# A change to a kernel

A Trainium2 kernel in raw Bass. Each change is traced through the code before it is run; then its result is given, and at the end why.

## The inputs

From the reference program:

~~~python
kernel_name = 'mk_adj_ffn_d1_adj_r2_c8e84a'
_drawn_inputs = setup_inputs
def setup_inputs(seed: int=0):
    np.random.seed(seed)
    _w = jnp.asarray
    def _rec_inputs():
        import jax
        import jax.numpy as jnp
        _gk = jax.random.key(seed)
        x = -0.0002928 + 1 * jax.random.normal(jax.random.fold_in(_gk, 1), (32, 256, 128), jnp.float32)
        _w = (1.0 + jnp.arange(256, dtype=jnp.float32)) ** (-0.5)
        _w = _w / _w.mean()
        _pij = jnp.clip(0.015625 * _w[:, None] * _w[None, :], 0.0, 1.0)
        _a = jax.random.uniform(jax.random.fold_in(_gk, 2), (32, 256, 256)) < _pij
        adj = _a.astype(jnp.int32)
        return (x, adj)
    x, adj = _rec_inputs()
    def _L0_gnn_setup():
        import jax, jax.numpy as jnp
        import numpy as np
        B, N, DIN, DOUT = (16, 512, 128, 128)
        NEG_SLOPE = 0.2
        key = jax.random.key(seed)
        k1, k2, k3, k4 = jax.random.split(key, 4)
        h = jax.random.normal(k1, (B, N, DIN), dtype=jnp.float32)
        adj_mask = jax.random.randint(k2, (B, N, N), 0, 2, dtype=jnp.int32)
        W = jax.random.normal(k3, (DOUT, DIN), dtype=jnp.float32) * (1.0 / np.sqrt(DIN))
        a = jax.random.normal(k4, (2 * DOUT,), dtype=jnp.float32) * (1.0 / np.sqrt(2 * DOUT))
        return {'h': h, 'adj_mask': adj_mask, 'W': W, 'a': a}
    _L0_gnn_all = _L0_gnn_setup()
    _L0_gnn_in = {k: v for k, v in _L0_gnn_all.items() if k in ('W', 'a')}
    del _L0_gnn_all
    def _L0_ffn_setup():
        import jax, jax.numpy as jnp
        import numpy as np
        TOP_K = 2
        LN_EPS = 1e-05
        key = jax.random.key(seed)
        ks = jax.random.split(key, 8)
        B, S, D, E, H = (16, 512, 128, 8, 512)
        x = jax.random.normal(ks[0], (B, S, D), dtype=jnp.float32)
        Wr = jax.random.normal(ks[1], (D, E), dtype=jnp.float32) * 0.1
        br = jnp.zeros((E,), dtype=jnp.float32)
        ln_g = jnp.ones((E, D), dtype=jnp.float32)
        ln_b = jnp.zeros((E, D), dtype=jnp.float32)
        W1 = jax.random.normal(ks[2], (E, D, H), dtype=jnp.float32) * (1.0 / np.sqrt(D))
        b1 = jnp.zeros((E, H), dtype=jnp.float32)
        W2 = jax.random.normal(ks[3], (E, H, D), dtype=jnp.float32) * (1.0 / np.sqrt(H))
        b2 = jnp.zeros((E, D), dtype=jnp.float32)
        return {'x': x, 'Wr': Wr, 'br': br, 'ln_g': ln_g, 'ln_b': ln_b, 'W1': W1, 'b1': b1, 'W2': W2, 'b2': b2}
    _L0_ffn_all = _L0_ffn_setup()
    _L0_ffn_in = {k: v for k, v in _L0_ffn_all.items() if k in ('Wr', 'br', 'ln_g', 'ln_b', 'W1', 'b1', 'W2', 'b2')}
    del _L0_ffn_all
    return {'x': x, 'adj': adj, 'L0_gnn_W': _L0_gnn_in['W'], 'L0_gnn_a': _L0_gnn_in['a'], 'L0_ffn_Wr': _L0_ffn_in['Wr'], 'L0_ffn_br': _L0_ffn_in['br'], 'L0_ffn_ln_g': _L0_ffn_in['ln_g'], 'L0_ffn_ln_b': _L0_ffn_in['ln_b'], 'L0_ffn_W1': _L0_ffn_in['W1'], 'L0_ffn_b1': _L0_ffn_in['b1'], 'L0_ffn_W2': _L0_ffn_in['W2'], 'L0_ffn_b2': _L0_ffn_in['b2']}
def setup_inputs(seed=0):
    import zlib
    import numpy as np
    out = dict(_drawn_inputs(seed))
    spreads = {'L0_ffn_br': (0.0, 0.1),
     'L0_ffn_ln_g': (1.0, 0.2),
     'L0_ffn_ln_b': (0.0, 0.1),
     'L0_ffn_b1': (0.0, 0.1),
     'L0_ffn_b2': (0.0, 0.1)}
    factors = {}
    for name, (base, spread) in spreads.items():
        noise = np.random.default_rng([zlib.crc32(name.encode()), seed]).standard_normal(out[name].shape)
        drawn = base * np.exp(spread * noise) if base else spread * noise
        out[name] = jnp.asarray(drawn.astype(out[name].dtype))
    for name, factor in factors.items():
        out[name] = (out[name] * factor).astype(out[name].dtype)
    return out
~~~

## The kernel

This version passes the check below. Parts that the changes do not touch are left out, as marked.

~~~python
from contextlib import ExitStack
import concourse.bass as bass
from concourse import mybir
F32 = mybir.dt.float32
BF16 = mybir.dt.bfloat16
I32 = mybir.dt.int32
U32 = mybir.dt.uint32
ALU = mybir.AluOpType
ACT = mybir.ActivationFunctionType
AX_X = mybir.AxisListType.X
P = 128
EPS = 1e-5
SLOPE = 0.2
MASKED = -1e36
FLOOR = -1e31
TINY = 1e-30
TOPK = 2
class Chain:
    def __init__(self, engine, s, name, n, per_pass):
        self.engine, self.sem, self.name, self.base, self.per_pass, self.k = engine, s[name], name, n * per_pass, per_pass, 0
    def mark(self, ins):
        self.k += 1
        ins.then_inc(self.sem, 1)
    def wait(self):
        self.engine.wait_ge(self.sem, self.base + self.k)
    def waits(self):
        return self.name, self.base + self.k
    def step(self, ins):
        self.mark(ins)
        yield
        self.wait()
    def close(self):
        assert self.k == self.per_pass, (self.k, self.per_pass)
def weave(*stages):
    stages = [g for g in stages if g is not None]
    while stages:
        for g in list(stages):
            if next(g, stages) is stages:
                stages.remove(g)
class Step:
    def __init__(self, n, slots):
        self.n, self.i, self.u, self.known = n, n // slots, n % slots, True
    @staticmethod
    def of_loop(i, u, slots):
        st = Step(0, slots)
        st.i, st.u, st.known = i + u // slots, u % slots, False
        st.n = slots * i + u
        return st
    def late(self, k):
        return bool(not self.known or self.n >= k)
def gat_moe(nc, x, adj, gat_w, gat_a, wr, br, ln_g, ln_b, w1, b1, w2, b2, out):
    B, N, D = x.shape
    E, _, H = w1.shape
    assert D == P and N == 2 * P and E == 8 and H % P == 0
    HC = H // P
    GS = 2
    TS = GS * N // P
    STEPS = B // GS
    TOK = B * N
    NT = TOK // P
    W = N
    PEELED = 4
    SLOTS2 = 4
    SLOTS3 = 4
    CONSTS = 14
    assert STEPS % 2 == 0 and STEPS > PEELED
    SLOTS = 256
    SC = SLOTS // P
    PB = 512 // SLOTS
    TILES = TOK * TOPK // SLOTS + E
    REGION = TOK + SLOTS
    SPARE = E * REGION
    SPARE_ROWS = E * SLOTS
    ROW = D + 4
    DEST, WGT = D, D + 1
    assert TILES % SLOTS2 == 0
    NP = HC + 3
    WCOLS = H + HC * D + NP
    G_COL = H + HC * D
    B_COL, B1_COL, B2_COL = G_COL + 1, G_COL + 2, G_COL + 2 + HC
    rows_dram = nc.dram_tensor("rows_by_expert", [SPARE + SPARE_ROWS, ROW], F32, kind="Internal").ap()
    y_dram = nc.dram_tensor("weighted_expert_rows", [TOK * TOPK, D], F32, kind="Internal").ap()
    x_t = x.rearrange("b (c p) d -> p (b c) d", p=P)
    adj_t = adj.rearrange("b (c p) j -> p (b c) j", p=P)
    out_t = out.rearrange("b (c p) d -> p (b c) d", p=P)
    y_t = y_dram.rearrange("(t p k) d -> p t (k d)", p=P, k=TOPK)
    with ExitStack() as ctx:
        def sb(name, shape, dt=F32):
            return ctx.enter_context(nc.sbuf_tensor(name, shape, dt))
        def sem(name):
            return ctx.enter_context(nc.semaphore(name))
        bank = [ctx.enter_context(nc.psum_tensor(f"bank{i}", [P, 512], F32)) for i in range(4)]
        pair = ctx.enter_context(nc.psum_tensor("pair", [P, 2, 512], F32))
        hid_a = ctx.enter_context(nc.psum_tensor("hid_a", [P, 2, 512], F32))
        ps_hnT, ps_ej, ps_O, ps_xtT = bank[0], bank[1], bank[2], bank[3]
        ps_Wh = pair[:, :, 0:2 * (D + 1)].rearrange("p b (t c) -> p b t c", c=D + 1)
        ps_PT = hid_a
        ps_logit = bank[3][:, 0:TS * E].rearrange("p (t e) -> p t e", e=E)
        ps_rank = hid_a[:, 1, 0:TS * E].rearrange("p (t e) -> p t e", e=E)
        ps_count = bank[0][:, 0:E]
# ... lines 101 to 103 left out
        ps_y = bank[2]
        ident = sb("ident", [P, P])
        before = sb("before", [P, P], BF16)
        ones_bf = sb("ones_bf", [P, P], BF16)
# ... lines 108 to 115 left out
        wa2_rep = sb("wa2_rep", [P, P])
        wr_sb = sb("wr_sb", [P, E])
        br_sb = sb("br_sb", [P, E])
        prow = sb("prow", [E, NP * P])
# ... lines 120 to 129 left out
        hnT = sb("hnT", [P, TS * P])
        Wh = sb("Wh", [P, 2, TS, D + 1])
        sc = sb("sc", [P, 2, TS, W])
        smax = sb("smax", [P, 2, TS])
# ... lines 134 to 141 left out
        PT = sb("PT", [P, GS, 2, W])
# ... lines 143 to 146 left out
        rstd2 = sb("rstd2", [P, 2, 2, TS])
        xt = sb("xt", [P, TS, D])
        xtT = sb("xtT", [P, TS * P])
        pay = sb("pay", [P, 2, TS, TOPK, ROW])
        logit = sb("logit", [P, 2, TS, E])
        top = sb("top", [P, 2, TOPK, TS])
        cand = sb("cand", [P, 2, TS, E])
        first = sb("first", [P, 2, TS])
        pick = sb("pick", [P, 2, TS, TOPK, E])
        both = sb("both", [P, 2, TS, E], BF16)
        both_sum = sb("both_sum", [P, E])
        seen = sb("seen", [P, E])
        seen_bf = sb("seen_bf", [P, 2, E], BF16)
        slot_of = sb("slot_of", [P, 2, TS, E])
        chosen = sb("chosen", [P, 2, TS, TOPK, E])
        pos = sb("pos", [P, 2, TS, TOPK], I32)
        dlt = sb("dlt", [P, 2, TS])
        ew = sb("ew", [P, 2, TS])
        wden = sb("wden", [P, 2, TS])
        dest = sb("dest", [P, TS, TOPK])
        cnt = sb("cnt", [1, E])
        cnt_up = sb("cnt_up", [1, E], I32)
# ... lines 169 to 190 left out
        s = {n: sem(n) for n in (
            "small_loaded", "wall_loaded", "spare_filled", "consts", "wT_ready", "wT_copied", "wa_ready", "wa_copied",
            "prow_T", "prow_copied", "pads_made",
            "x_loaded0", "x_loaded1", "adj_loaded0", "adj_loaded1",
            "mneg_made", "hn_made", "hnT_ready", "hnT_copied", "ej_ready", "wh_ready", "wh_copied",
            "scores_made", "bias_made", "exps_made", "p_made", "pT0_ready", "pT1_ready", "pT0_copied", "pT1_copied",
            "O_ready", "x1_made", "xt_made", "xn_made", "xn_copied", "xtT_ready", "xtT_copied", "logits_ready",
            "logits_read", "gap_made", "ew_made", "both_made", "rank_ready", "rank_read", "pos_made", "weights_made",
            "dest_made", "dest_next", "scattered0", "scattered1", "dve_a1", "dve_a2", "dve_b1", "dve_b2", "dve_c1", "dve_c2",
            "count_ready", "shift2_made", "res_out2", "res_out3", "ypair_in2", "ypair_in3", "dve_plan", "plan_made", "pads_written",
            "rows_in0", "rows_in1", "rows_in2", "rows_in3", "wexp_in0", "wexp_in1", "wexp_in2", "wexp_in3",
            "meta_made", "var1_made", "var2_made", "rstd1_made", "rstd2_made", "seen_final", "wa2_made", "xT_ready", "xeT_made", "hid_ready", "gelu_made",
            "yT_ready", "yT_made", "y_ready", "yw_made", "y_out0", "y_out1", "y_out2", "y_out3",
            "ypair_in0", "ypair_in1", "osum_made", "res_made", "res_out0", "res_out1")}
        count_regs = {}
        def wait_apart(engine, *waits):
            counts = []
            for j, (name, v) in enumerate(waits):
                if not isinstance(v, int):
                    key = (engine.engine, j)
                    if key not in count_regs:
                        count_regs[key] = engine.alloc_register(f"count{j}")
                    engine.reg_mov(count_regs[key], v)
                    v = engine.snap(count_regs[key])
                counts.append((name, v))
            engine.wait_ge(s["consts"], CONSTS)
            for name, v in counts:
                engine.wait_ge(s[name], v)
        def walk_part1(engine, run):
            for n in range(PEELED):
                run(*(Step(n - k, 2) if n >= k else None for k in range(4)))
            with engine.Fori(PEELED // 2, STEPS // 2) as i:
                for u in range(2):
                    run(*(Step.of_loop(i, u - k, 2) for k in range(4)))
            for n in range(STEPS, STEPS + 3):
                run(*(Step(n - k, 2) if n - k < STEPS else None for k in range(4)))
        def walk_part2(engine, run):
            for n in range(2 * SLOTS2):
                run(*(Step(n - k, SLOTS2) if n >= k else None for k in range(4)))
            with engine.Fori(2, TILES // SLOTS2) as i:
                for u in range(SLOTS2):
                    run(*(Step.of_loop(i, u - k, SLOTS2) for k in range(4)))
            for n in range(TILES, TILES + 3):
                run(*(Step(n - k, SLOTS2) if n - k < TILES else None for k in range(4)))
        block = ctx.enter_context(nc.Block())
        @block.sync
        def _(sp):
            sp.dma_start(gatw_sb[:, :], gat_w).then_inc(s["small_loaded"], 16)
            with nc.allow_non_contiguous_dma(reason="256 numbers"):
                sp.dma_start(gata_sb[:, :], gat_a.rearrange("(k p) -> p k", p=P)).then_inc(s["small_loaded"], 16)
            sp.dma_start(wr_sb[:, :], wr).then_inc(s["small_loaded"], 16)
            sp.dma_start(br_sb[:, :], br.partition_broadcast(P)).then_inc(s["small_loaded"], 16)
            sp.dma_start(prow[:, 0:P], ln_g).then_inc(s["small_loaded"], 16)
# ... lines 244 to 246 left out
            def load_step(st):
                if st.late(2):
                    sp.wait_ge(s["var1_made"], st.n - 1)
                sp.dma_start(xall[:, bass.ds(TS * st.n, TS), :], x_t[:, bass.ds(TS * st.n, TS), :])\
                  .then_inc(s[f"x_loaded{st.u}"], 16)
                if st.late(2):
                    sp.wait_ge(s["mneg_made"], st.n - 1)
                sp.dma_start(adj_sb[:, st.u], adj_t[:, bass.ds(TS * st.n, TS), :]).then_inc(s[f"adj_loaded{st.u}"], 16)
# ... lines 255 to 263 left out
            def store_pads(first_row, done):
                sp.dma_start(rows_dram[bass.ds(first_row, SLOTS), :].rearrange("(p c) r -> p c r", c=SC),
                             pad_rows[:, :, :]).then_inc(s[done], 16)
# ... lines 267 to 272 left out
            for u in range(2):
                sp.wait_ge(s[f"scattered{u}"], 16 * TS * TOPK * (STEPS // 2))
            sp.wait_ge(s["spare_filled"], 16 * E)
            sp.wait_ge(s["pads_written"], 16 * E)
# ... lines 277 to 297 left out
            def load_pair(st):
                if st.late(SLOTS3):
                    sp.wait_ge(s["res_made"], st.n - (SLOTS3 - 1))
                sp.dma_start(ypair[:, st.u], y_t[:, bass.ds(TS * st.n, TS), :]).then_inc(s[f"ypair_in{st.u}"], 16)
# ... lines 302 to 307 left out
        def _(pool):
            done = 0
            def built(ins):
                nonlocal done
                done += 1
                ins.then_inc(s["consts"], 1)
                pool.wait_ge(s["consts"], done)
            built(pool.memset(ident[:, :], 0.0))
            built(pool.affine_select(out=ident[:, :], in_=ident[:, :], compare_op=ALU.not_equal, fill=1.0,
                                     base=0, pattern=[[-1, P]], channel_multiplier=1))
            built(pool.memset(ones_bf[:, :], 1.0))
# ... lines 319 to 324 left out
            built(pool.tensor_copy(iota_t[:, :], count_i[0:1, 0:TILES]))
            built(pool.iota(count_i[:, 0:TS * TOPK], pattern=[[P * TOPK, TS], [1, TOPK]], base=0,
                            channel_multiplier=TOPK))
            built(pool.tensor_copy(dest[:, :, :], count_i[:, 0:TS * TOPK].rearrange("p (t k) -> p t k", k=TOPK)))
            built(pool.memset(seen[:, :], 0.0))
            built(pool.memset(nhalf[:, :, :], -0.5))
            built(pool.memset(pay[:, :, :, :, :], 0.0))
            assert done == CONSTS
            pool.memset(pad_rows[:, :, :], 0.0).then_inc(s["pads_made"], 1)
            pool.wait_ge(s["pads_made"], 1)
            pool.memset(pad_rows[:, :, DEST:DEST + 1].bitcast(I32), TOK * TOPK).then_inc(s["pads_made"], 1)
            def root1(st):
                wait_apart(pool, ("var1_made", st.n + 1))
                pool.tensor_tensor(rstd1[:, st.u], var1[:, st.u], nhalf[:, 0], ALU.pow).then_inc(s["rstd1_made"], 1)
            def root2(st):
                wait_apart(pool, ("var2_made", st.n + 1))
                pool.tensor_tensor(rstd2[:, st.u], var2[:, st.u], nhalf[:, :, :], ALU.pow)\
                    .then_inc(s["rstd2_made"], 1)
            def address(st):
                if st.late(2):
                    wait_apart(pool, (f"scattered{st.u}", 16 * TS * TOPK * st.i))
                pool.tensor_copy(pay[:, st.u, :, :, DEST].bitcast(I32), dest[:, :, :]).then_inc(s["dest_made"], 1)
                wait_apart(pool, ("dest_made", st.n + 1))
                pool.tensor_scalar(dest[:, :, :], dest[:, :, :], float(TS * P * TOPK), None, ALU.add)\
                    .then_inc(s["dest_next"], 1)
                wait_apart(pool, ("dest_next", st.n + 1), ("xn_copied", st.n + 1), ("xn_made", st.n + 1),
                           ("pos_made", st.n + 1), ("weights_made", st.n + 1))
            def send(st, tiles):
                for t in tiles:
                    for k in range(TOPK):
                        pool.indirect_dma_start(
                            out=rows_dram[:, :],
                            out_offset=bass.IndirectOffsetOnAxis(ap=pos[:, st.u, t, k:k + 1], axis=0),
                            in_=pay[:, st.u, t, k, :], in_offset=None).then_inc(s[f"scattered{st.u}"], 16)
            def run(a, b, c, d):
                if a:
                    root1(a)
                if d:
                    send(d, range(TS // 2, TS))
                if c:
                    address(c)
                    send(c, range(TS // 2))
                if b:
                    root2(b)
            walk_part1(pool, run)
            def send_y(r):
                wait_apart(pool, ("yw_made", r.n + 1))
                for c in range(SC):
                    pool.indirect_dma_start(
                        out=y_dram[:, :],
                        out_offset=bass.IndirectOffsetOnAxis(ap=goes_to[:, r.u, c:c + 1], axis=0),
                        in_=yw[:, r.u, c, :], in_offset=None,
                        bounds_check=TOK * TOPK - 1, oob_is_err=False).then_inc(s[f"y_out{r.u}"], 16)
            walk_part2(pool, lambda r0, r1, r2, r3: r3 and send_y(r3))
        @block.scalar
        def _(act):
            act.wait_ge(s["wT_ready"], 1)
            act.copy(wcat[:, 0:D], ps_hnT[:, 0:D]).then_inc(s["wT_copied"], 1)
            def exps(a, tiles):
                for t in tiles:
                    act.activation(ex_hi[:, a.u, t], sc[:, a.u, t], ACT.Exp, bias=bias_hi[:, a.u, t:t + 1])
                    last = act.activation(ex_lo[:, a.u, t], sc[:, a.u, t], ACT.Exp,
                                          bias=bias_lo[:, a.u, t:t + 1], scale=SLOPE)
                last.then_inc(s["exps_made"], 1)
            def normed(b, which, to):
                for t in range(TS):
                    last = act.activation(to[:, t], xall[:, bass.ds(TS * b.n + t, 1), :].rearrange("p a d -> p (a d)"),
                                          ACT.Identity, bias=shift2[:, b.u, which, t:t + 1],
                                          scale=rstd2[:, b.u, which, t:t + 1])
                return last
            def run(a, b, c, d):
                if b:
                    for g in range(GS):
                        act.wait_ge(s[f"pT{g}_ready"], b.n + 1)
                        if b.late(1):
                            act.wait_ge(s["O_ready"], b.n)
                        act.copy(PT[:, g].rearrange("p j i -> p (j i)"), ps_PT[:, g, :]).then_inc(s[f"pT{g}_copied"], 1)
                if c:
                    act.wait_ge(s["gap_made"], c.n + 1)
                    act.activation(ew[:, c.u], dlt[:, c.u], ACT.Exp).then_inc(s["ew_made"], 1)
                if a:
                    act.wait_ge(s["hnT_ready"], a.n + 1)
                    if a.late(1):
                        act.wait_ge(s["wh_ready"], a.n)
                    act.copy(hnT[:, :], ps_hnT[:, :]).then_inc(s["hnT_copied"], 1)
                    act.wait_ge(s["wh_ready"], a.n + 1)
                    if a.late(2):
                        act.wait_ge(s["O_ready"], a.n - 1)
                        act.wait_ge(s["bias_made"], a.n - 1)
                    act.copy(Wh[:, a.u].rearrange("p (b t) c -> p b (t c)", b=2),
                             pair[:, :, 0:2 * (D + 1)]).then_inc(s["wh_copied"], 1)
                    act.wait_ge(s["bias_made"], a.n + 1)
                    act.wait_ge(s["scores_made"], a.n + 1)
                    if a.late(2):
                        act.wait_ge(s["pT1_ready"], a.n - 1)
                        act.wait_ge(s["p_made"], GS * (a.n - 1))
                    exps(a, range(TS // 2))
                if b:
                    wait_apart(act, ("shift2_made", b.n + 1), ("rstd2_made", b.n + 1),
                               *[("xtT_ready", b.n)] * b.late(1))
                    normed(b, 0, xt).then_inc(s["xt_made"], 1)
                if a:
                    exps(a, range(TS // 2, TS))
                if b:
                    act.wait_ge(s["xtT_ready"], b.n + 1)
                    if b.late(1):
                        act.wait_ge(s["logits_ready"], b.n)
                    act.copy(xtT[:, :], ps_xtT[:, :]).then_inc(s["xtT_copied"], 1)
                    if b.late(2):
                        wait_apart(act, (f"scattered{b.u}", 16 * TS * TOPK * b.i))
                    normed(b, 1, pay[:, b.u, :, 0, 0:D]).then_inc(s["xn_made"], 1)
                    act.wait_ge(s["xn_made"], b.n + 1)
                    act.copy(pay[:, b.u, :, 1, 0:D], pay[:, b.u, :, 0, 0:D]).then_inc(s["xn_copied"], 1)
            walk_part1(act, run)
            def gelu(r):
                act.wait_ge(s[f"wexp_in{r.u}"], 16 * (r.i + 1))
                if r.late(2):
                    act.wait_ge(s["yT_ready"], r.n - 1)
                for c in range(HC):
                    if c % PB == 0:
                        act.wait_ge(s["hid_ready"], HC // PB * r.n + c // PB + 1)
                    act.activation(hidT[:, r.u % 2, c], ps_hid[r.u % 2][:, c // PB, bass.ts(c % PB, SLOTS)], ACT.Gelu,
                                   bias=wexp[:, r.u, B1_COL + c:B1_COL + c + 1]).then_inc(s["gelu_made"], 1)
            walk_part2(act, lambda r0, r1, r2, r3: r1 and gelu(r1))
            def store_out(st):
                act.wait_ge(s["res_made"], st.n + 1)
                act.dma_start(out_t[:, bass.ds(TS * st.n, TS), :], res[:, st.u]).then_inc(s[f"res_out{st.u}"], 16)
            for n in range(SLOTS3):
                store_out(Step(n, SLOTS3))
            with act.Fori(1, STEPS // SLOTS3) as i:
                for u in range(SLOTS3):
                    store_out(Step.of_loop(i, u, SLOTS3))
            for u in range(SLOTS3):
                act.wait_ge(s[f"res_out{u}"], 16 * (STEPS // SLOTS3))
        @block.tensor
        def _(pe):
            pe.wait_ge(s["consts"], CONSTS)
            pe.wait_ge(s["small_loaded"], 16 * 8)
            pe.transpose(ps_hnT[:, 0:D], gatw_sb[:, :], ident[:, :]).then_inc(s["wT_ready"], 1)
            pe.matmul(ps_ej[:, 0:2], gatw_sb[:, :], gata_sb[:, :], start=True, stop=True).then_inc(s["wa_ready"], 1)
            for c in range(NP):
                last = pe.transpose(ps_O[:, bass.ts(c, E)], prow[:, bass.ts(c, P)], ident[0:E, 0:E])
            last.then_inc(s["prow_T"], 1)
            pe.wait_ge(s["wT_copied"], 1)
            pe.wait_ge(s["wa_copied"], 1)
            pe.wait_ge(s["prow_copied"], 1)
            def rank(st):
                pe.wait_ge(s["both_made"], st.n + 1)
                pe.wait_ge(s["pT1_copied"], min(st.n + 2, STEPS) if st.known else st.n + 2)
                pe.matmul(ps_rank, before[:, :], both[:, st.u], start=True, stop=False)
                for t in range(TS - 1):
                    pe.matmul(ps_rank[:, t + 1:TS], ones_bf[:, :],
                              both[:, st.u, t].unsqueeze(1).to_broadcast([P, TS - 1 - t, E]), start=False, stop=False)
                pe.matmul(ps_rank, ones_bf[:, :], seen_bf[:, st.u].unsqueeze(1).to_broadcast([P, TS, E]),
                          start=False, stop=True).then_inc(s["rank_ready"], 1)
            def run(a, b, c, d):
                if b:
                    if b.late(2):
                        pe.wait_ge(s["rank_read"], b.n - 1)
                    for g in range(GS):
                        pe.wait_ge(s["p_made"], GS * b.n + g + 1)
                        if b.late(1):
                            pe.wait_ge(s[f"pT{g}_copied"], b.n)
                        for it in range(2):
                            for jc in range(2):
                                last = pe.transpose(ps_PT[:, g, jc * W + it * P:jc * W + (it + 1) * P],
                                                    ex_hi[:, b.u, 2 * g + it, bass.ts(jc, P)], ident[:, :])
                        last.then_inc(s[f"pT{g}_ready"], 1)
                if a:
                    pe.wait_ge(s["hn_made"], a.n + 1)
                    if a.late(1):
                        pe.wait_ge(s["hnT_copied"], a.n)
                    for t in range(TS):
                        last = pe.transpose(ps_hnT[:, bass.ts(t, P)], hn[:, t], ident[:, :])
                    last.then_inc(s["hnT_ready"], 1)
                if c:
                    rank(c)
                if b:
                    pe.wait_ge(s["pT0_copied"], b.n + 1)
                    pe.wait_ge(s["pT1_copied"], b.n + 1)
                    pe.wait_ge(s["wh_copied"], b.n + 1)
                    if b.late(1):
                        pe.wait_ge(s["x1_made"], b.n)
                    for t in range(TS):
                        for jc in range(2):
                            last = pe.matmul(ps_O[:, bass.ts(t, P)], PT[:, t // 2, jc, bass.ts(t % 2, P)],
                                             Wh[:, b.u, 2 * (t // 2) + jc, 0:D], start=(jc == 0), stop=(jc == 1))
                    last.then_inc(s["O_ready"], 1)
                if a:
                    pe.wait_ge(s["hnT_copied"], a.n + 1)
                    if a.late(1):
                        pe.wait_ge(s["scores_made"], a.n)
                    pe.matmul(ps_ej[:, :], wa2_rep[:, :], hnT[:, :], start=True, stop=True).then_inc(s["ej_ready"], 1)
                    if a.late(1):
                        pe.wait_ge(s["wh_copied"], a.n)
                    for t in range(TS):
                        last = pe.matmul(ps_Wh[:, t // 2, t % 2], hnT[:, bass.ts(t, P)], wcat[:, :],
                                         start=True, stop=True)
                    last.then_inc(s["wh_ready"], 1)
                if b:
                    pe.wait_ge(s["xt_made"], b.n + 1)
                    if b.late(1):
                        pe.wait_ge(s["logits_read"], b.n)
                    for t in range(TS):
                        last = pe.transpose(ps_xtT[:, bass.ts(t, P)], xt[:, t], ident[:, :])
                    last.then_inc(s["xtT_ready"], 1)
                    pe.wait_ge(s["xtT_copied"], b.n + 1)
                    for t in range(TS):
                        last = pe.matmul(ps_logit[:, t], xtT[:, bass.ts(t, P)], wr_sb[:, :], start=True, stop=True)
                    last.then_inc(s["logits_ready"], 1)
            walk_part1(pe, run)
            pe.wait_ge(s["seen_final"], 1)
            pe.matmul(ps_count, ones_bf[:, :], seen_bf[:, 0], start=True, stop=True).then_inc(s["count_ready"], 1)
            def run(r0, r1, r2, r3):
                if r0:
                    pe.wait_ge(s[f"rows_in{r0.u}"], 16 * (r0.i + 1))
                    if r0.late(2):
                        pe.wait_ge(s["xeT_made"], r0.n - 1)
                    for c in range(SC):
                        last = pe.transpose(ps_xT[r0.u % 2][:, bass.ts(c, P)],
                                            rows[:, r0.u, c, 0:D], ident[:, :])
                    last.then_inc(s["xT_ready"], 1)
                if r1:
                    pe.wait_ge(s["xeT_made"], r1.n + 1)
                    pe.wait_ge(s[f"wexp_in{r1.u}"], 16 * (r1.i + 1))
                    if r1.late(2):
                        pe.wait_ge(s["gelu_made"], HC * (r1.n - 1))
                    for c in range(HC):
                        last = pe.matmul(ps_hid[r1.u % 2][:, c // PB, bass.ts(c % PB, SLOTS)],
                                         wexp[:, r1.u, bass.ts(c, P)], xeT[:, r1.u % 2], start=True, stop=True)
                        if c % PB == PB - 1:
                            last.then_inc(s["hid_ready"], 1)
                if r2:
                    if r2.late(1):
                        pe.wait_ge(s["yT_made"], r2.n)
                    for c in range(HC):
                        pe.wait_ge(s["gelu_made"], HC * r2.n + c + 1)
                        last = pe.matmul(ps_yT[:, 0:SLOTS], wexp[:, r2.u, H + c * D:H + (c + 1) * D],
                                         hidT[:, r2.u % 2, c], start=(c == 0), stop=(c == HC - 1))
                    last.then_inc(s["yT_ready"], 1)
                if r3:
                    pe.wait_ge(s["yT_made"], r3.n + 1)
                    if r3.late(1):
                        pe.wait_ge(s["yw_made"], r3.n)
                    for c in range(SC):
                        last = pe.transpose(ps_y[:, bass.ts(c, P)],
                                            yT[:, r3.u % 2, bass.ts(c, P)], ident[:, :])
                    last.then_inc(s["y_ready"], 1)
            walk_part2(pe, run)
        @block.vector
        def _(dve):
# ... lines 576 to 583 left out
            dve.tensor_copy(wall[:, :, G_COL:G_COL + NP],
                            ps_O[:, 0:NP * E].rearrange("p (c e) -> p e c", e=E)).then_inc(s["prow_copied"], 1)
            def mask(a):
                wait_apart(dve, (f"adj_loaded{a.u}", 16 * (a.i + 1)),
                           *[("scores_made", a.n - 1)] * a.late(2))
                dve.tensor_scalar(mneg[:, a.u], adj_sb[:, a.u], 0, MASKED, ALU.is_equal, ALU.mult)\
                   .then_inc(s["mneg_made"], 1)
                yield
            def variance_in(a):
                ch = Chain(dve, s, "dve_a1", a.n, 2)
                wait_apart(dve, (f"x_loaded{a.u}", 16 * (a.i + 1)))
                for t in range(TS):
                    last = dve.bn_stats(st1[:, a.u, t], xall[:, bass.ds(TS * a.n + t, 1), :].rearrange("p a d -> p (a d)"))
                ch.mark(last)
                yield
                wait_apart(dve, ch.waits())
                for t in range(TS):
                    last = dve.bn_aggr(mv1[:, a.u, t], st1[:, a.u, t])
                yield from ch.step(last)
                dve.tensor_scalar(var1[:, a.u], mv1[:, a.u, :, 1], EPS, None, ALU.add).then_inc(s["var1_made"], 1)
                ch.close()
            def norm_in(a):
                dve.wait_ge(s["rstd1_made"], a.n + 1)
                if a.late(1):
                    dve.wait_ge(s["hnT_ready"], a.n)
                for t in range(TS):
                    last = dve.tensor_scalar(hn[:, t], xall[:, bass.ds(TS * a.n + t, 1), :].rearrange("p a d -> p (a d)"),
                                             mv1[:, a.u, t, 0:1], rstd1[:, a.u, t:t + 1], ALU.subtract, ALU.mult)
                    if t == TS - 1:
                        last.then_inc(s["hn_made"], 1)
                    yield
            def scores(a):
                ch = Chain(dve, s, "dve_a2", a.n, 2)
                wait_apart(dve, ("mneg_made", a.n + 1), ("ej_ready", a.n + 1),
                           *[("exps_made", 2 * (a.n - 1))] * a.late(2))
                for t in range(TS):
                    last = dve.tensor_tensor_reduce(sc[:, a.u, t], mneg[:, a.u, t], ps_ej[:, bass.ts(t // 2, W)], 1.0,
                                                    -3e38, ALU.add, ALU.max, smax[:, a.u, t:t + 1])
                last.then_inc(s["scores_made"], 1)
                yield
                dve.wait_ge(s["scores_made"], a.n + 1)
                dve.wait_ge(s["wh_copied"], a.n + 1)
                ei = Wh[:, a.u, :, D]
                yield from ch.step(dve.scalar_tensor_tensor(
                    out=vmax[:, a.u], in0=smax[:, a.u], scalar=FLOOR, in1=ei, op0=ALU.max, op1=ALU.add))
                yield from ch.step(dve.scalar_tensor_tensor(
                    out=emax[:, a.u], in0=vmax[:, a.u], scalar=SLOPE, in1=vmax[:, a.u], op0=ALU.mult, op1=ALU.max))
                dve.tensor_tensor(bias_hi[:, a.u], ei, emax[:, a.u], ALU.subtract)
                dve.scalar_tensor_tensor(out=bias_lo[:, a.u], in0=ei, scalar=SLOPE, in1=emax[:, a.u],
                                         op0=ALU.mult, op1=ALU.subtract).then_inc(s["bias_made"], 1)
                ch.close()
            def soften(b):
                ch = Chain(dve, s, "dve_b1", b.n, 2)
                for t in range(TS):
                    if t % 2 == 0:
                        dve.wait_ge(s["exps_made"], 2 * b.n + t // 2 + 1)
                    last = dve.scalar_tensor_tensor(out=ex_hi[:, b.u, t], in0=ex_lo[:, b.u, t], scalar=1.0,
                                                    in1=ex_hi[:, b.u, t], op0=ALU.mult, op1=ALU.max,
                                                    accum_out=rsum[:, b.u, t:t + 1])
                    if t % 2:
                        last.then_inc(s["p_made"], 1)
                    yield
                dve.wait_ge(s["p_made"], GS * (b.n + 1))
                yield from ch.step(dve.tensor_scalar(rsum[:, b.u], rsum[:, b.u], TINY, None, ALU.max))
                yield from ch.step(dve.reciprocal(rinv[:, b.u], rsum[:, b.u]))
                ch.close()
            def x1_of(b):
                return [xall[:, bass.ds(TS * b.n + t, 1), :].rearrange("p a d -> p (a d)") for t in range(TS)]
            def residual(b):
                ch = Chain(dve, s, "dve_b2", b.n, 2)
                dve.wait_ge(s["O_ready"], b.n + 1)
                x1 = x1_of(b)
                for t in range(TS):
                    last = dve.scalar_tensor_tensor(out=x1[t], in0=ps_O[:, bass.ts(t, P)], scalar=rinv[:, b.u, t:t + 1],
                                                    in1=x1[t], op0=ALU.mult, op1=ALU.add)
                last.then_inc(s["x1_made"], 1)
                yield
                wait_apart(dve, ("x1_made", b.n + 1))
                for t in range(TS):
                    last = dve.bn_stats(st2[:, b.u, t], x1[t])
                ch.mark(last)
                yield
                wait_apart(dve, ch.waits())
                for t in range(TS):
                    last = dve.bn_aggr(mv2[:, b.u, t], st2[:, b.u, t])
                yield from ch.step(last)
                var = mv2[:, b.u, :, 1]
                dve.tensor_scalar(var2[:, b.u, 0], var, EPS, None, ALU.add)
                dve.tensor_scalar(var2[:, b.u, 1], var, 1.0 + EPS, EPS * EPS, ALU.mult, ALU.add)\
                   .then_inc(s["var2_made"], 1)
                ch.close()
            def shift_out(b):
                dve.wait_ge(s["rstd2_made"], b.n + 1)
                if b.late(2):
                    dve.wait_ge(s["xn_made"], b.n - 1)
                dve.scalar_tensor_tensor(out=shift2[:, b.u], in0=mv2[:, b.u, :, 0].unsqueeze(1).to_broadcast([P, 2, TS]),
                                         scalar=-1.0, in1=rstd2[:, b.u], op0=ALU.mult, op1=ALU.mult)\
                   .then_inc(s["shift2_made"], 1)
            def choose(c):
                ch = Chain(dve, s, "dve_c1", c.n, 14)
                u = c.u
                def over_e(v):
                    return v.unsqueeze(2).to_broadcast([P, TS, E])
                def over_t(v):
                    return v.unsqueeze(1).to_broadcast([P, TS, E])
                dve.wait_ge(s["logits_ready"], c.n + 1)
                dve.tensor_tensor(logit[:, u], ps_logit, over_t(br_sb[:, :]), ALU.add).then_inc(s["logits_read"], 1)
                yield
                dve.wait_ge(s["logits_read"], c.n + 1)
                for k in range(TOPK):
                    yield from ch.step(dve.tensor_reduce(top[:, u, k], logit[:, u], AX_X, ALU.max))
                    yield from ch.step(dve.tensor_tensor(cand[:, u], logit[:, u], over_e(top[:, u, k]), ALU.is_equal))
                    yield from ch.step(dve.scalar_tensor_tensor(
                        out=cand[:, u], in0=cand[:, u], scalar=-float(E), in1=over_t(iota_e[:, :]),
                        op0=ALU.mult, op1=ALU.add))
                    yield from ch.step(dve.tensor_reduce(first[:, u], cand[:, u], AX_X, ALU.min))
                    yield from ch.step(dve.tensor_tensor(pick[:, u, :, k], cand[:, u], over_e(first[:, u]), ALU.is_equal))
                    if k == 0:
                        yield from ch.step(dve.scalar_tensor_tensor(
                            out=logit[:, u], in0=pick[:, u, :, 0], scalar=MASKED, in1=logit[:, u],
                            op0=ALU.mult, op1=ALU.add))
                dve.tensor_tensor(dlt[:, u], top[:, u, 1], top[:, u, 0], ALU.subtract).then_inc(s["gap_made"], 1)
                if c.late(2):
                    dve.wait_ge(s["rank_ready"], c.n - 1)
                ch.mark(dve.tensor_copy(seen_bf[:, u], seen[:, :]))
                dve.tensor_tensor(both[:, u], pick[:, u, :, 0], pick[:, u, :, 1], ALU.add).then_inc(s["both_made"], 1)
                yield
                dve.wait_ge(s["both_made"], c.n + 1)
                yield from ch.step(dve.tensor_reduce(both_sum[:, :], both[:, u].rearrange("p t e -> p e t"), AX_X, ALU.add))
                yield from ch.step(dve.tensor_tensor(seen[:, :], seen[:, :], both_sum[:, :], ALU.add))
                ch.close()
            def place(c):
                ch = Chain(dve, s, "dve_c2", c.n, 3)
                u = c.u
                dve.wait_ge(s["rank_ready"], c.n + 1)
                dve.tensor_tensor(slot_of[:, u], ps_rank, region0[:, :].unsqueeze(1).to_broadcast([P, TS, E]),
                                  ALU.add).then_inc(s["rank_read"], 1)
                yield
                dve.wait_ge(s["rank_read"], c.n + 1)
                for k in range(TOPK):
                    last = dve.tensor_tensor(chosen[:, u, :, k], slot_of[:, u], pick[:, u, :, k], ALU.mult)
                yield from ch.step(last)
                if c.late(2):
                    dve.wait_ge(s[f"scattered{u}"], 16 * TS * TOPK * c.i)
                with nc.allow_low_precision(reason="rows below 2**24: exact"):
                    dve.tensor_reduce(pos[:, u], chosen[:, u], AX_X, ALU.add).then_inc(s["pos_made"], 1)
                dve.wait_ge(s["ew_made"], c.n + 1)
                yield from ch.step(dve.tensor_scalar(wden[:, u], ew[:, u], 1.0, None, ALU.add))
                yield from ch.step(dve.reciprocal(pay[:, u, :, 0, WGT], wden[:, u]))
                dve.tensor_tensor(pay[:, u, :, 1, WGT], ew[:, u], pay[:, u, :, 0, WGT], ALU.mult)\
                   .then_inc(s["weights_made"], 1)
                ch.close()
            def run(a, b, c, d):
                weave(c and choose(c), a and variance_in(a), b and soften(b), a and mask(a))
                weave(a and norm_in(a))
                weave(b and residual(b), c and place(c))
                weave(a and scores(a))
                if b:
                    shift_out(b)
            walk_part1(dve, run)
            dve.tensor_copy(seen_bf[:, 0], seen[:, :]).then_inc(s["seen_final"], 1)
            dve.wait_ge(s["count_ready"], 1)
            ch = Chain(dve, s, "dve_plan", 0, 12)
            def seq(ch, ins):
                ch.mark(ins)
                ch.wait()
            seq(ch, dve.tensor_copy(cnt[:, :], ps_count[0:1]))
            dve.tensor_tensor(pad_at[:, :], cnt[:, :], region0[0:1, :], ALU.add)
            seq(ch, dve.tensor_scalar(cnt_up[:, :], cnt[:, :], float(SLOTS - 1), None, ALU.add))
            seq(ch, dve.tensor_scalar(ntile_i[:, :], cnt_up[:, :], SLOTS.bit_length() - 1, None,
                                      ALU.logical_shift_right))
            seq(ch, dve.tensor_copy(ends[0][:, :], ntile_i[:, :]))
            for j in range(3):
                w = 1 << j
                dve.tensor_copy(ends[j + 1][:, 0:w], ends[j][:, 0:w])
                seq(ch, dve.tensor_tensor(ends[j + 1][:, w:E], ends[j][:, w:E], ends[j][:, 0:E - w], ALU.add))
            seq(ch, dve.tensor_tensor(past[:, :, :], iota_t[:, :].unsqueeze(2).to_broadcast([1, TILES, E]),
                                      ends[3][:, :].unsqueeze(1).to_broadcast([1, TILES, E]), ALU.is_ge))
            dve.tensor_reduce(tile_e[:, :], past[:, :, :], AX_X, ALU.add)
            seq(ch, dve.tensor_tensor(past_n[:, :, :], past[:, :, :],
                                      ends[0][:, :].unsqueeze(1).to_broadcast([1, TILES, E]), ALU.mult))
            seq(ch, dve.tensor_reduce(tile_j[:, :], past_n[:, :, :], AX_X, ALU.add))
            seq(ch, dve.tensor_tensor(tile_j[:, :], iota_t[:, :], tile_j[:, :], ALU.subtract))
            seq(ch, dve.tensor_scalar(tile_j[:, :], tile_j[:, :], float(SLOTS), None, ALU.mult))
            ch.close()
            dve.tensor_scalar(plan_e[:, :], tile_e[:, :], float(E - 1), None, ALU.min)
            dve.scalar_tensor_tensor(out=plan_row[:, :], in0=tile_e[:, :], scalar=float(REGION), in1=tile_j[:, :],
                                     op0=ALU.mult, op1=ALU.add).then_inc(s["plan_made"], 1)
            def run(r0, r1, r2, r3):
                if r0:
                    dve.wait_ge(s[f"rows_in{r0.u}"], 16 * (r0.i + 1))
                    if r0.late(SLOTS2):
                        dve.wait_ge(s["yw_made"], r0.n - (SLOTS2 - 1))
                    dve.tensor_copy(meta[:, r0.u], rows[:, r0.u, :, DEST:WGT + 1]).then_inc(s["meta_made"], 1)
                    dve.wait_ge(s["xT_ready"], r0.n + 1)
                    dve.wait_ge(s[f"wexp_in{r0.u}"], 16 * (r0.i + 1))
                    if r0.late(2):
                        dve.wait_ge(s["hid_ready"], HC // PB * (r0.n - 1))
                    dve.tensor_scalar(xeT[:, r0.u % 2], ps_xT[r0.u % 2][:, 0:SLOTS],
                                      wexp[:, r0.u, G_COL:G_COL + 1], wexp[:, r0.u, B_COL:B_COL + 1],
                                      ALU.mult, ALU.add).then_inc(s["xeT_made"], 1)
                if r2:
                    dve.wait_ge(s["yT_ready"], r2.n + 1)
                    if r2.late(2):
                        dve.wait_ge(s["y_ready"], r2.n - 1)
                    dve.tensor_scalar(yT[:, r2.u % 2], ps_yT[:, 0:SLOTS],
                                      wexp[:, r2.u, B2_COL:B2_COL + 1], None, ALU.add).then_inc(s["yT_made"], 1)
                if r3:
                    dve.wait_ge(s["y_ready"], r3.n + 1)
                    dve.wait_ge(s["meta_made"], r3.n + 1)
                    if r3.late(SLOTS2):
                        dve.wait_ge(s[f"y_out{r3.u}"], 16 * SC * r3.i)
                    dve.tensor_copy(goes_to[:, r3.u], meta[:, r3.u, :, 0].bitcast(I32))
                    for c in range(SC):
                        last = dve.tensor_scalar(yw[:, r3.u, c],
                                                 ps_y[:, bass.ts(c, P)],
                                                 meta[:, r3.u, c, 1:2], None, ALU.mult)
                    last.then_inc(s["yw_made"], 1)
# ... lines 802 to 817 left out
_INS = ["x", "adj", "L0_gnn_W", "L0_gnn_a", "L0_ffn_Wr", "L0_ffn_br", "L0_ffn_ln_g", "L0_ffn_ln_b",
        "L0_ffn_W1", "L0_ffn_b1", "L0_ffn_W2", "L0_ffn_b2"]
def kernel(**inputs):
# ... lines 821 to 826 left out
    for name in _INS:
        a = _np.ascontiguousarray(inputs[name])
        arrays[f"in_{name}_dram"] = a
        args.append(nc.dram_tensor(f"in_{name}_dram", a.shape, _mybir.dt.from_np(a.dtype), kind="ExternalInput").ap())
    args.append(nc.dram_tensor("out_0_dram", inputs["x"].shape, _mybir.dt.float32, kind="ExternalOutput").ap())
# ... lines 832 to 835 left out
~~~

## The check

Each version is built for the chip and then run in the instruction-level simulator with its race detector on. The run must end, and the outputs must be finite and agree with the reference within bounds. A version can fail by a data race, a semaphore race, a deadlock, NaN or inf, wrong values, a read of memory that it has not written, or a refusal by the build. The simulator fills memory that was never written with NaN and refuses most reads of bytes that still belong to an earlier tile.

## Change 1, to the kernel above

~~~diff
--- before.py
+++ after.py
@@ -357,13 +357,13 @@
                             out_offset=bass.IndirectOffsetOnAxis(ap=pos[:, st.u, t, k:k + 1], axis=0),
                             in_=pay[:, st.u, t, k, :], in_offset=None).then_inc(s[f"scattered{st.u}"], 16)
             def run(a, b, c, d):
+                if d:
+                    address(d)
+                    send(d, range(1))
                 if a:
                     root1(a)
                 if d:
-                    send(d, range(TS // 2, TS))
-                if c:
-                    address(c)
-                    send(c, range(TS // 2))
+                    send(d, range(1, TS))
                 if b:
                     root2(b)
             walk_part1(pool, run)
@@ -393,6 +393,10 @@
                                           scale=rstd2[:, b.u, which, t:t + 1])
                 return last
             def run(a, b, c, d):
+                if c:
+                    wait_apart(act, ("shift2_made", c.n + 1), ("rstd2_made", c.n + 1),
+                               *[("xtT_ready", c.n)] * c.late(1))
+                    normed(c, 0, xt).then_inc(s["xt_made"], 1)
                 if b:
                     for g in range(GS):
                         act.wait_ge(s[f"pT{g}_ready"], b.n + 1)
@@ -400,13 +404,22 @@
                             act.wait_ge(s["O_ready"], b.n)
                         act.copy(PT[:, g].rearrange("p j i -> p (j i)"), ps_PT[:, g, :]).then_inc(s[f"pT{g}_copied"], 1)
                 if c:
-                    act.wait_ge(s["gap_made"], c.n + 1)
-                    act.activation(ew[:, c.u], dlt[:, c.u], ACT.Exp).then_inc(s["ew_made"], 1)
+                    act.wait_ge(s["xtT_ready"], c.n + 1)
+                    if c.late(1):
+                        act.wait_ge(s["logits_ready"], c.n)
+                    act.copy(xtT[:, :], ps_xtT[:, :]).then_inc(s["xtT_copied"], 1)
                 if a:
                     act.wait_ge(s["hnT_ready"], a.n + 1)
                     if a.late(1):
                         act.wait_ge(s["wh_ready"], a.n)
                     act.copy(hnT[:, :], ps_hnT[:, :]).then_inc(s["hnT_copied"], 1)
+                if c:
+                    if c.late(2):
+                        wait_apart(act, (f"scattered{c.u}", 16 * TS * TOPK * c.i))
+                    normed(c, 1, pay[:, c.u, :, 0, 0:D]).then_inc(s["xn_made"], 1)
+                    act.wait_ge(s["xn_made"], c.n + 1)
+                    act.copy(pay[:, c.u, :, 1, 0:D], pay[:, c.u, :, 0, 0:D]).then_inc(s["xn_copied"], 1)
+                if a:
                     act.wait_ge(s["wh_ready"], a.n + 1)
                     if a.late(2):
                         act.wait_ge(s["O_ready"], a.n - 1)
@@ -419,22 +432,11 @@
                         act.wait_ge(s["pT1_ready"], a.n - 1)
                         act.wait_ge(s["p_made"], GS * (a.n - 1))
                     exps(a, range(TS // 2))
-                if b:
-                    wait_apart(act, ("shift2_made", b.n + 1), ("rstd2_made", b.n + 1),
-                               *[("xtT_ready", b.n)] * b.late(1))
-                    normed(b, 0, xt).then_inc(s["xt_made"], 1)
+                if c:
+                    act.wait_ge(s["gap_made"], c.n + 1)
+                    act.activation(ew[:, c.u], dlt[:, c.u], ACT.Exp).then_inc(s["ew_made"], 1)
                 if a:
                     exps(a, range(TS // 2, TS))
-                if b:
-                    act.wait_ge(s["xtT_ready"], b.n + 1)
-                    if b.late(1):
-                        act.wait_ge(s["logits_ready"], b.n)
-                    act.copy(xtT[:, :], ps_xtT[:, :]).then_inc(s["xtT_copied"], 1)
-                    if b.late(2):
-                        wait_apart(act, (f"scattered{b.u}", 16 * TS * TOPK * b.i))
-                    normed(b, 1, pay[:, b.u, :, 0, 0:D]).then_inc(s["xn_made"], 1)
-                    act.wait_ge(s["xn_made"], b.n + 1)
-                    act.copy(pay[:, b.u, :, 1, 0:D], pay[:, b.u, :, 0, 0:D]).then_inc(s["xn_copied"], 1)
             walk_part1(act, run)
             def gelu(r):
                 act.wait_ge(s[f"wexp_in{r.u}"], 16 * (r.i + 1))
@@ -490,6 +492,13 @@
                                 last = pe.transpose(ps_PT[:, g, jc * W + it * P:jc * W + (it + 1) * P],
                                                     ex_hi[:, b.u, 2 * g + it, bass.ts(jc, P)], ident[:, :])
                         last.then_inc(s[f"pT{g}_ready"], 1)
+                if c:
+                    pe.wait_ge(s["xt_made"], c.n + 1)
+                    if c.late(1):
+                        pe.wait_ge(s["logits_read"], c.n)
+                    for t in range(TS):
+                        last = pe.transpose(ps_xtT[:, bass.ts(t, P)], xt[:, t], ident[:, :])
+                    last.then_inc(s["xtT_ready"], 1)
                 if a:
                     pe.wait_ge(s["hn_made"], a.n + 1)
                     if a.late(1):
@@ -498,18 +507,10 @@
                         last = pe.transpose(ps_hnT[:, bass.ts(t, P)], hn[:, t], ident[:, :])
                     last.then_inc(s["hnT_ready"], 1)
                 if c:
-                    rank(c)
-                if b:
-                    pe.wait_ge(s["pT0_copied"], b.n + 1)
-                    pe.wait_ge(s["pT1_copied"], b.n + 1)
-                    pe.wait_ge(s["wh_copied"], b.n + 1)
-                    if b.late(1):
-                        pe.wait_ge(s["x1_made"], b.n)
+                    pe.wait_ge(s["xtT_copied"], c.n + 1)
                     for t in range(TS):
-                        for jc in range(2):
-                            last = pe.matmul(ps_O[:, bass.ts(t, P)], PT[:, t // 2, jc, bass.ts(t % 2, P)],
-                                             Wh[:, b.u, 2 * (t // 2) + jc, 0:D], start=(jc == 0), stop=(jc == 1))
-                    last.then_inc(s["O_ready"], 1)
+                        last = pe.matmul(ps_logit[:, t], xtT[:, bass.ts(t, P)], wr_sb[:, :], start=True, stop=True)
+                    last.then_inc(s["logits_ready"], 1)
                 if a:
                     pe.wait_ge(s["hnT_copied"], a.n + 1)
                     if a.late(1):
@@ -522,16 +523,18 @@
                                          start=True, stop=True)
                     last.then_inc(s["wh_ready"], 1)
                 if b:
-                    pe.wait_ge(s["xt_made"], b.n + 1)
+                    pe.wait_ge(s["pT0_copied"], b.n + 1)
+                    pe.wait_ge(s["pT1_copied"], b.n + 1)
+                    pe.wait_ge(s["wh_copied"], b.n + 1)
                     if b.late(1):
-                        pe.wait_ge(s["logits_read"], b.n)
+                        pe.wait_ge(s["x1_made"], b.n)
                     for t in range(TS):
-                        last = pe.transpose(ps_xtT[:, bass.ts(t, P)], xt[:, t], ident[:, :])
-                    last.then_inc(s["xtT_ready"], 1)
-                    pe.wait_ge(s["xtT_copied"], b.n + 1)
-                    for t in range(TS):
-                        last = pe.matmul(ps_logit[:, t], xtT[:, bass.ts(t, P)], wr_sb[:, :], start=True, stop=True)
-                    last.then_inc(s["logits_ready"], 1)
+                        for jc in range(2):
+                            last = pe.matmul(ps_O[:, bass.ts(t, P)], PT[:, t // 2, jc, bass.ts(t % 2, P)],
+                                             Wh[:, b.u, 2 * (t // 2) + jc, 0:D], start=(jc == 0), stop=(jc == 1))
+                    last.then_inc(s["O_ready"], 1)
+                if c:
+                    rank(c)
             walk_part1(pe, run)
             pe.wait_ge(s["seen_final"], 1)
             pe.matmul(ps_count, ones_bf[:, :], seen_bf[:, 0], start=True, stop=True).then_inc(s["count_ready"], 1)
@@ -734,12 +737,13 @@
                    .then_inc(s["weights_made"], 1)
                 ch.close()
             def run(a, b, c, d):
-                weave(c and choose(c), a and variance_in(a), b and soften(b), a and mask(a))
+                if c:
+                    shift_out(c)
+                weave(b and soften(b), a and variance_in(a), a and mask(a))
                 weave(a and norm_in(a))
-                weave(b and residual(b), c and place(c))
-                weave(a and scores(a))
-                if b:
-                    shift_out(b)
+                weave(c and choose(c))
+                weave(a and scores(a), b and residual(b))
+                weave(c and place(c))
             walk_part1(dve, run)
             dve.tensor_copy(seen_bf[:, 0], seen[:, :]).then_inc(s["seen_final"], 1)
             dve.wait_ge(s["count_ready"], 1)
~~~

### Trace

1. The diff, in order.
 - Pool `run`: `address` and all sends move to stage d; `send(d, range(1))` precedes `root1(a)`, and `root2(b)` stays last. Touches pay, dest, pos, scattered0/1.
 - Scalar `run`: both `normed` calls, the ps_xtT copy and the pay copy move from b to c; the `ew` exponential moves between the halves of `exps(a)`.
 - Tensor `run`: the xt transposes and logit matmuls move to c (bank 3). The O matmuls (bank 2) come after the Wh matmuls, and `rank(c)` (second bank of hid_a) goes last.
 - Vector `run`: `shift_out(c)` is first, `choose(c)` follows `norm_in`, `scores(a)` is woven with `residual(b)`, and `place(c)` is last.

2. Indices. At trip n, a=n, b=n-1, c=n-2, d=n-3. Trip 2 is the first with c=0, trip 3 the first with d=0. With B=32 and GS=2, STEPS=16: trip 17 has c=15, and trip 18 has d=15. Peeled trips are 0 to 3; the loop runs i=2..7, and the tail is 16 to 18. Every stage therefore runs 16 times, and the chain totals 14, 3 and 2 are unchanged.

3. Can the vector queue stop at `shift_out(c)`? Trip 2 needs rstd2_made >= 1, from `root2(0)` in Pool trip 1, fed by `residual(0)` in vector trip 1. Trip 10 (c=8) needs rstd2_made >= 9 from Pool trip 9, and xn_made >= 7, which is step 6 from scalar trip 8. Both producers lie in earlier trips, and the second wait also protects shift2[c.u] from its reader two steps back.

4. The scalar queue at trip 10: `normed(8,0)` waits shift2_made 9, available once vector trip 10 begins. That requires `place(7)` to end, which needs ew_made 8 from scalar trip 9. The PT copies wait on pT ready 10 for b=9. The tensor engine makes those transposes first, after p_made from `soften(9)`, whose exponentials ended scalar trip 9. Next xtT_ready 9 needs xt_made 9, already produced. The hnT copy needs hn_made 11, then `normed(8,1)` proceeds. No circular demand appears so far.

5. Does the tensor queue meet the scalar order? Its order is pT(b), xtT(c), hnT(a), logits(c), ej/Wh(a), O(b), rank(c). The scalar engine copies xtT before hnT, while logits wait only xtT_copied. Vector `norm_in(a)` needs nothing from logits, and `choose(c)` comes after hn_made. `scores(a)` needs ej_ready; its later wh_copied wait is met after Wh(a) and the scalar copy. Woven `residual(b)` waits O_ready, which needs pT copies, old wh_copied and x1_made n-1, not bias_made(a). `rank(c)` needs both_made, from `choose(c)` already finished. `place(c)` waits rank_ready, increments rank_read, then needs ew_made; the scalar engine reaches it after the first exponentials, whose bias_made came from `scores(a)`. The chain runs forward.

6. Pool at trip 10: `address(7)` waits xn_copied, xn_made, pos_made and weights_made, all 8, made by scalar and vector trip 9. Then `root1(10)` waits var1_made 11, early in vector trip 10, so `norm_in(10)` is served. `root2(9)` comes after `residual(9)`. Trip 18 drains d=15. No Pool wait reaches forward.

7. Is rstd2 overwritten under a reader, now that scalar reads it a trip later? `root2(b)` at trip 3 writes slot 0 (b=2) while the earlier reader is `normed(0,...)` in scalar trip 2. Pool trip 3 first runs `address(0)`, which waits xn_made 1 and xn_copied 1. Those follow both normed calls on the strict FIFO scalar queue. The vector read in `shift_out(0)` precedes shift2_made 1, on which scalar waited. This closes for b=9, d=7 equally. The reused mv2[b.u] has its `shift_out` reader covered as well: hnT_copied and Wh work of the prior trip lead through ACT to waits vector has passed. var2[b.u] was read by `root2(b-2)`, awaited in `shift_out(b-2)`.

8. Bank 3: transposes for c wait logits_read >= c.n, so the earlier vector read of ps_logit is over. Logit matmuls wait xtT_copied >= c.n+1, so the scalar read is over. The Trainium skill's PSUM page says two engines on one bank and quadrant must be kept apart in time; these waits do that.

9. hid_a second bank: `rank(c)` waits `pT1_copied` >= min(c.n+2, 16). At c=8 that is 10, the copy of b=9 in this trip. At c=15 it is 16, already reached. The next pT transposes, b=10, wait rank_read >= 9, which is `place(8)`. At trip 3, b=2 waits 1, which is `place(0)`. Step 0 of b and step 1 precede any rank. Both directions are ordered.

10. Banks 0, 1, 2 and pair: hnT waits hnT_copied a.n; ej waits scores_made a.n; Wh waits wh_copied a.n; O waits x1_made b.n. The O wait went along with its moved block; the others are unchanged.

11. Scalar-side SBUF. xt: `("xtT_ready", c.n)` proves the previous transposes have read it. xtT: logits_ready c.n. PT: O_ready b.n. Wh[a.u]: O_ready a.n-1 covers step a-2, whose O matmuls are in tensor trip n-1, and bias_made a.n-1 covers the column-D reader. `exps(a)` retains pT1_ready and p_made waits. Each holds.

12. pay, pos and scattered. For c=8, i=4: scalar waits scattered0 >= 16*4*2*4=512, the sends of steps 0, 2, 4, 6. Step 6 is d in Pool trip 9, so this is reachable from trip 10. Can step 8's DMA completions fill the count instead? The Trainium skill's DMA page warns of in-flight transfers sharing a semaphore. Step 8 sends wait xn_copied 9 and pos_made 9, both after the scalar and vector waits for 512, so none is in flight. `send(d, range(1))` and `send(d, range(1, TS))` give 2+6=8 transfers, the same 128. DEST is written by `address(d)`, after the same count.

13. First-use readiness: pay is memset by Pool; scalar's `wait_apart` before `normed(0,0)` waits CONSTS, before any pay write. The vector queue has passed CONSTS in `variance_in`. Does normed read final x1 values? The vector engine waited x1_made before bn_stats, and shift2_made follows.

14. Vector same-engine reads: rinv is awaited by `ch.step` in `soften` before `residual`. pick, top and cand end in steps awaited by `choose` before `place`; both_sum and seen too. `both` and seen_bf reuse wait rank_ready c.n-1. dlt reuse is behind ew_made in `place(c-2)`, and ew reuse is behind gap_made, issued after that `place`, whose multiply precedes it with later awaited chain steps.

15. End of part 1: the last `place(15)` waited rank_ready 16, so seen_bf[:,0] may be rewritten; bank 0's last copy was awaited before ej(15). Part 2's PSUM aliases are partly left out, but its rows depend on plan_made and finished scatters.

16. Forecast: no cycle, lost wait or changed arithmetic was found. The riskiest new access is `root2(b)` overwriting rstd2 after the delayed `normed`; it is closed by `("xn_made", st.n + 1)` in `address(d)`, now earlier on the same queue. A pass is expected.

Verdict before the run: it passes the check (chance of passing: 90 in 100).

### Result

The version passed the check.

## Why change 1 passed

A near version deadlocked:

~~~text
DeadlockException: Deadlock detected!
simulate(): machine quiescent with 19 timeline(s) still parked — deadlock:
  core 0 I-1152: parked on SemWait { wait: SyncWait { sync_type: semaphore, id: 117, ant_name: Some("hnT_ready"), wait_mode: sem_ge_imm, wait_value: Some(3), wait_reg: None }, receive_overhead_ns: 4 }
  core 0 I-1757: parked on SemWait { wait: SyncWait { sync_type: semaphore, id: 116, ant_name: Some("hn_made"), wait_mode: sem_ge_imm, wait_value: Some(3), wait_reg: None }, receive_overhead_ns: 12 }
[cut]
~~~

From that version to this one:

~~~diff
--- before.py
+++ after.py
@@ -741,5 +741,6 @@
                     shift_out(c)
                 weave(b and soften(b), a and variance_in(a), a and mask(a))
-                weave(a and norm_in(a), c and choose(c))
+                weave(a and norm_in(a))
+                weave(c and choose(c))
                 weave(a and scores(a), b and residual(b))
                 weave(c and place(c))
~~~

The easiest place to break is the vector `run`, at trip 2 (a=2, c=0). `choose(c)` opens with `dve.wait_ge(s["logits_ready"], c.n + 1)`, and the change moved the logit matmuls to stage c, behind the hnT transposes on the tensor queue. Those transposes wait `pe.wait_ge(s["hn_made"], a.n + 1)`, whose increment comes only at `t == TS - 1` in `norm_in`. The separate `weave(a and norm_in(a))` issues all four tiles before `weave(c and choose(c))` can block.

The near version had `weave(a and norm_in(a), c and choose(c))`. After tile 0 the generator yields and `choose(0)` puts its wait for logits_ready 1 in front of tiles 1 to 3. Vector then needs the logits, the tensor queue needs hn_made 3, and hn_made 3 sits behind vector's wait. The message shows the waits for `hn_made` at 3 and for `hnT_ready` at 3, the latter being scalar's wait before the hnT copy. Vector's own parked wait is in the cut part, so it is read from the code.

The rule comes from the code: each queue issues its waits in program order. In the kernel before the change, `choose(c)` also preceded `norm_in(a)`, but the logits came from stage b of the previous trip. A hang of the near version on a chip is not run.

The trace in hindsight. The forecast was right. Step 5 decided it: it sets the tensor order "pT(b), xtT(c), hnT(a), logits(c)" beside "Vector `norm_in(a)` needs nothing from logits, and `choose(c)` comes after hn_made", which is exactly the order the near version lost. Step 4 supplies the scalar side with hn_made 11 at trip 10, the counterpart of 3 at trip 2.

Step 7 on `mv2` is loose, naming only "hnT_copied and Wh work" without quoting the waits. Step 15 touches part 2 aliases that are partly left out. The result settles both for the simulator's check only.

To carry over. When a producer moves behind another wait on its engine's queue, check every woven consumer: its first blocking wait must not be issued before the last instruction on its own queue that releases the producer's queue. Here, all tiles of `norm_in(a)` must precede the `logits_ready` wait of `choose(c)`.
